# A change to a kernel

A Trainium2 kernel in raw Bass. Each change is traced through the code before it is run; then its result is given, and at the end why.

## The inputs

From the reference program:

~~~python
kernel_name = 'mk_adj_resnorm_d4_adj_r2_a78c4e'
~~~

The reference program's inputs, by name, type and shape:

~~~text
x: float32 [2048, 512]
adj: float32 [2048, 2048]
L0_gnn_W_seq: float32 [512, 512]
L0_gnn_a1: float32 [32]
L0_gnn_a2: float32 [32]
L0_gnn_W_out: float32 [512, 512]
L0_gnn_b_out: float32 [512]
L2_gnn_W1: float32 [512, 64]
L2_gnn_W2: float32 [64, 64]
L2_gnn_W3: float32 [512, 64]
L2_gnn_U1_0: float32 [512, 512]
L2_gnn_U1_1: float32 [512, 512]
L2_gnn_U2_0: float32 [512, 512]
L2_gnn_U2_1: float32 [512, 512]
L2_gnn_gamma: float32 [512]
L2_gnn_beta: float32 [512]
L3_gnn_weight: float32 [512, 512]
L3_gnn_bias: float32 [512]
~~~

## The kernel

This version passes the check below. Parts that the changes do not touch are left out, as marked.

~~~python
from contextlib import ExitStack
import numpy as np
import concourse.bass as bass
from concourse import mybir
F32 = mybir.dt.float32
F16 = mybir.dt.float16
BF16 = mybir.dt.bfloat16
ALU = mybir.AluOpType
ACT = mybir.ActivationFunctionType
AX = mybir.AxisListType
RMAX = bass.bass_isa.ReduceOp.max
DS = bass.DynSlice
P = 128
N = 2048
D = 512
NT = N // P
FT = D // P
HEADS = 16
DH = D // HEADS
DC = DH + 1
QW = 512
QT = QW // P
NQ = N // QW
DA = 64
PARTS = 3
STEPS = 2
# ... lines 27 to 35 left out
SLOTS = 2
def done(t):
    return t + 1 + SLOTS
def freed(t):
    return t + 1
def hold(eng, sem, count, held):
    eng.wait_ge(sem, count)
    eng.sem_inc(held, 1)
class Chain:
    def __init__(self, eng, sem):
        self.eng, self.sem, self.n = eng, sem, 0
        eng.sem_clear(sem)
    def add(self, ins):
        self.n += 1
        ins.then_inc(self.sem, 1)
    def link(self, ins):
        self.add(ins)
        self.eng.wait_ge(self.sem, self.n)
def copied_by_vector(nc, out, src):
    return nc.vector.tensor_scalar(out, src, 1.0, None, ALU.mult)
class Room:
    def __init__(self, nc, offset):
        self.nc, self.at = nc, offset
    def take(self, name, shape, dtype):
        size = int(np.prod(shape[1:])) * mybir.dt.size(dtype)
        t = self.nc.alloc_sbuf_tensor_at(name, shape, dtype, offset=self.at)
        self.at += (size + 31) // 32 * 32
        assert self.at <= self.nc.sbuf_usable_end, (name, self.at)
        return t
class Kept:
    def __init__(self, nc):
        room = Room(nc, (nc.sbuf_base + 31) // 32 * 32)
        self.AT = room.take("AT", [P, NT, N], BF16)
        self.ident = room.take("ident", [P, P], F32)
        self.identb = room.take("identb", [P, P], BF16)
        self.eps = room.take("eps", [P, 1], F32)
        self.rscale = room.take("rscale", [P, NT], F32)
        self.dinv = room.take("dinv", [P, NT], F32)
        self.mv = room.take("mv", [P, NT, 2], F32)
        self.pool_held = nc.alloc_semaphore("pool_held")
        self.tensor_held = nc.alloc_semaphore("tensor_held")
        self.vector_held = nc.alloc_semaphore("vector_held")
        self.scalar_held = nc.alloc_semaphore("scalar_held")
        self.start = room.at
        self.X = room.take("X", [P, NT, D], F32)
        self.parts_at = room.at
        self.X3 = room.take("X3", [P, NT, PARTS, D], BF16)
# ... lines 83 to 85 left out
def tile_rows(dram, i):
    return dram[DS(i * P, P), :]
# ... lines 88 to 91 left out
        last = nc.tensor.transpose(out[:, f, :], src[:, f * P:(f + 1) * P], ident[:])
# ... lines 93 to 95 left out
        last = nc.tensor.matmul(out, xT[:, f, :], w[:, f, :], start=first and f == 0, stop=final and f == FT - 1)
# ... lines 97 to 108 left out
def prepare_adjacency(nc, k, adjT):
    room = Room(nc, k.start)
# ... lines 111 to 129 left out
    vec = nc.alloc_semaphore("prep_vec")
    with nc.psum_tensor("ps_rowsum", [P, 512], F32) as ps, nc.psum_tensor("ps_row", [1, N], F32) as psR, \
            nc.Block() as block:
        @block.sync
        def _(sp):
            with sp.Fori(0, NT // RING) as g:
                for u in range(RING):
                    sp.wait_ge(cast_done, g * RING + u + 1)
                    sp.dma_start(raw[u][:], tile_rows(adjT, g * RING + u)).then_inc(raw_in[u], 16)
        @block.gpsimd
        def _(pool):
            nc.gpsimd.memset(k.ident[:], 0.0).then_inc(ident_made, 1)
            pool.wait_ge(ident_made, 1)
            nc.gpsimd.affine_select(out=k.ident[:], in_=k.ident[:], compare_op=ALU.not_equal, fill=1.0, base=0,
                                    pattern=[[-1, P]], channel_multiplier=1).then_inc(ident_made, 1)
            pool.wait_ge(ident_made, 2)
            nc.gpsimd.tensor_copy(k.identb[:], k.ident[:])
        @block.scalar
        def _(act):
            act.sem_inc(cast_done, RING)
            with act.Fori(0, NT // RING) as g:
                for u in range(RING):
                    t = g * RING + u
                    act.wait_ge(raw_in[u], g * 16 + 16)
                    nc.scalar.activation(k.AT[:, t, :], raw[u][:], ACT.Copy,
                                         accum_out=colsum[:, DS(t, 1)]).then_inc(cast_done, 1)
            act.wait_ge(row_summed, 1)
            nc.scalar.copy(row[:], psR[:]).then_inc(row_ready, 1)
            act.wait_ge(deg_ready, 1)
            nc.scalar.activation(root[:], deg[:], ACT.Sqrt).then_inc(root_ready, 1)
# ... lines 160 to 196 left out
        room = Room(nc, k.start)
# ... lines 198 to 206 left out
    room = Room(nc, gat.start)
# ... lines 208 to 233 left out
    vec = nc.alloc_semaphore("sc_vec")
    with ExitStack() as ctx:
        psT = [ctx.enter_context(nc.psum_tensor(f"sc_psT{u}", [P, FT, P], F32)) for u in range(SLOTS)]
        psY = [ctx.enter_context(nc.psum_tensor(f"sc_psY{u}", [P, D], F32)) for u in range(SLOTS)]
        psS = [ctx.enter_context(nc.psum_tensor(f"sc_psS{u}", [P, 512], F32)) for u in range(SLOTS)]
        block = ctx.enter_context(nc.Block())
        @block.sync
        def _(sp):
            sp.dma_start(w[:], in_blocks(W_seq)).then_inc(w_in, 16)
            sp.dma_start(a1r[:], a1.partition_broadcast(P)).then_inc(w_in, 16)
            sp.dma_start(a2r[:], a2.partition_broadcast(P)).then_inc(w_in, 16)
            with sp.Fori(0, NT // SLOTS) as g:
                for u in range(SLOTS):
                    sp.wait_ge(x_turned, freed(g * SLOTS + u))
                    sp.dma_start(xin[u][:], tile_rows(x, g * SLOTS + u)).then_inc(x_in[u], 16)
            sp.wait_ge(s1T_ready, done(NT - 1))
            sp.dma_start(s1_rows, s1T[:]).then_inc(s1_out, 16)
            sp.wait_ge(s1_out, 16)
# ... lines 252 to 304 left out
        def _(pool):
            pool.wait_ge(most_ready, 1)
            nc.gpsimd.partition_all_reduce(most_all[:], most[:], P, RMAX).then_inc(most_all_ready, 1)
# ... lines 308 to 343 left out
def lower_slope_sums(nc, k, gat):
    AT_ONCE = 4
    HC = HEADS * DC // 2
    room = Room(nc, gat.start)
    V3 = [room.take(f"lo_V3_{n}", [P, NT, 2, HC], BF16) for n in range(2)]
    assert room.at <= k.upper, (room.at, k.upper)
    room = Room(nc, k.top)
    V3.append(room.take("lo_V3_2", [P, NT, 2, HC], BF16))
    whole = [room.take(f"lo_whole{u}", [P, HEADS, DC], F32) for u in range(SLOTS)]
    rest = room.take("lo_rest", [P, HEADS * DC], F32)
    weighed = nc.alloc_semaphore("lo_weighed")
    split = nc.alloc_semaphore("lo_split")
    summed = nc.alloc_semaphore("lo_summed")
    kept = nc.alloc_semaphore("lo_kept")
    vec = nc.alloc_semaphore("lo_vec")
    with ExitStack() as ctx:
        ps = [ctx.enter_context(nc.psum_tensor(f"lo_ps{n}", [P, 2, 512], F32)) for n in range(AT_ONCE)]
        block = ctx.enter_context(nc.Block())
        @block.gpsimd
        def _(pool):
            with pool.Fori(0, NT // SLOTS) as g:
                for u in range(SLOTS):
                    t = g * SLOTS + u
                    hold(pool, split, freed(t), k.pool_held)
                    weight = gat.vl[:, DS(t, 1), :].rearrange("p a h -> p (a h)").unsqueeze(2)
                    rows = gat.seq[:, DS(t, 1), :].rearrange("p a (h d) -> p (a h) d", d=DH)
                    nc.gpsimd.tensor_tensor(whole[u][:, :, 0:DH], rows, weight.broadcast_to([P, HEADS, DH]),
                                            ALU.mult).then_inc(weighed, 1)
                    nc.gpsimd.tensor_copy(whole[u][:, :, DH:DC], weight).then_inc(weighed, 1)
        @block.vector
        def _(dve):
            dve.sem_inc(split, SLOTS)
            with dve.Fori(0, NT // SLOTS) as g:
                for u in range(SLOTS):
                    t = g * SLOTS + u
                    ch = Chain(dve, vec)
                    parts = [v[:, t, :, :].rearrange("p c n -> p (c n)") for v in V3]
                    rows = whole[u][:].rearrange("p h d -> p (h d)")
                    dve.wait_ge(weighed, t * 2 + 2)
                    ch.link(copied_by_vector(nc, parts[0], rows))
                    ch.link(nc.vector.tensor_tensor(rest[:], rows, parts[0], ALU.subtract))
                    ch.link(copied_by_vector(nc, parts[1], rest[:]))
                    nc.vector.tensor_tensor(parts[2], rest[:], parts[1], ALU.subtract).then_inc(split, 1)
                    hold(dve, split, done(t), k.vector_held)
# ... lines 388 to 412 left out
        def _(act):
            with act.Fori(0, NT // AT_ONCE) as g:
                for n in range(AT_ONCE):
                    i = g * AT_ONCE + n
                    act.wait_ge(summed, i + 1)
                    nc.scalar.copy(k.C[:, i, :, :].rearrange("p (c h) d -> p c (h d)", c=2),
                                   ps[n][:, :, 0:HC]).then_inc(kept, 1)
def attention_heads(nc, k, gat, s1_rows):
    BY_SIGMOID = 9
    BOTH = 2 * DC
    room = Room(nc, gat.start)
    B = [room.take(f"B{u}", [P, NT, QW], BF16) for u in range(SLOTS)]
    V3 = [room.take("hd_V3_0", [P, NT, PARTS * BOTH], BF16)]
    assert room.at <= k.upper, (room.at, k.upper)
    room = Room(nc, k.top)
# ... lines 428 to 440 left out
    with ExitStack() as ctx:
        ps = [ctx.enter_context(nc.psum_tensor(f"hd_ps{u}", [P, 2, 512], F32)) for u in range(SLOTS)]
        block = ctx.enter_context(nc.Block())
        @block.sync
        def _(sp):
            with sp.Fori(0, HEADS) as h:
                for q in range(NQ):
                    sp.wait_ge(masked, freed(h * NQ + q))
                    sp.dma_start(s1b[q % 2][:], s1_rows[h, q * QW:(q + 1) * QW].partition_broadcast(P)
                                 ).then_inc(s1_in[q % 2], 16)
# ... lines 451 to 466 left out
        def _(pe):
            pe.sem_inc(summed, SLOTS)
            with pe.Fori(0, HEADS // 2) as g:
                for v in range(2):
                    h = g * 2 + v
                    pe.wait_ge(v_split, h + 1)
                    for q in range(NQ):
                        pe.wait_ge(masked, done(h * NQ + q))
                        pe.wait_ge(copied, freed(h * NQ + q))
                        for i in range(QT):
                            for j in range(NT):
                                last = nc.tensor.matmul(
# ... lines 479 to 482 left out
        def _(act):
            def compare(h, q):
                act.wait_ge(s1_in[q % 2], h * (16 * NQ // 2) + 16 * (q // 2 + 1))
                hold(act, summed, freed(h * NQ + q), k.scalar_held)
                for j in range(BY_SIGMOID):
                    last = nc.scalar.activation(B[q % 2][:, j, :], s1b[q % 2][:], ACT.Sigmoid,
# ... lines 489 to 510 left out
        def _(pool):
            def split_v(h, v):
# ... lines 513 to 519 left out
                parts = [V3[v][:, :, a * BOTH:(a + 1) * BOTH] for a in range(PARTS)]
# ... lines 521 to 552 left out
def attention_output(nc, k, x, W_out, b_out):
    room = Room(nc, k.parts_at)
# ... lines 555 to 567 left out
    turned = nc.alloc_semaphore("ao_turned")
# ... lines 569 to 573 left out
    vec = nc.alloc_semaphore("ao_vec")
    with ExitStack() as ctx:
        psT = [ctx.enter_context(nc.psum_tensor(f"ao_psT{u}", [P, FT, P], F32)) for u in range(SLOTS)]
        psY = [ctx.enter_context(nc.psum_tensor(f"ao_psY{u}", [P, D], F32)) for u in range(SLOTS)]
        block = ctx.enter_context(nc.Block())
        @block.sync
        def _(sp):
            sp.dma_start(w[:], in_blocks(W_out)).then_inc(w_in, 16)
            sp.dma_start(bias[:], b_out.partition_broadcast(P)).then_inc(w_in, 16)
            with sp.Fori(0, NT // SLOTS) as g:
                for u in range(SLOTS):
                    t = g * SLOTS + u
                    sp.wait_ge(rows_ready, freed(t))
                    sp.dma_start(xin[u][:], tile_rows(x, t)).then_inc(x_in[u], 16)
# ... lines 588 to 668 left out
def sources_outside(nc, pe, ready, outs, stationary, parts):
    def source(j, start, stop):
        for sem, count in ready(j):
            pe.wait_ge(sem, count)
        for n, out in enumerate(outs):
            for p in range(PARTS):
                last = nc.tensor.matmul(out, stationary(j, n), parts[:, j, p, :], start=start and p == 0,
# ... lines 676 to 681 left out
def normalised_sum(nc, k, adj, x1):
    QUARTERS = NT // QT
    RING = 3
    room = Room(nc, k.upper)
# ... lines 686 to 691 left out
    offset = room.take("ns_offset", [P, NT], F32)
# ... lines 693 to 695 left out
    made = nc.alloc_semaphore("ns_made")
    root_ready = nc.alloc_semaphore("ns_root_ready")
    rstd_ready = nc.alloc_semaphore("ns_rstd_ready")
    x1_ready = nc.alloc_semaphore("ns_x1_ready")
    scaled = nc.alloc_semaphore("ns_scaled")
    x1_out = [nc.alloc_semaphore(f"ns_x1_out{u}") for u in range(SLOTS)]
    split = nc.alloc_semaphore("ns_split")
    summed = nc.alloc_semaphore("ns_summed")
    kept = nc.alloc_semaphore("ns_kept")
    vec = nc.alloc_semaphore("ns_vec")
    with ExitStack() as ctx:
        psG = ctx.enter_context(nc.psum_tensor("ns_psG", [P, QT, D], F32))
        ps = [ctx.enter_context(nc.psum_tensor(f"ns_ps{u}", [P, D], F32)) for u in range(SLOTS)]
        block = ctx.enter_context(nc.Block())
        @block.sync
        def _(sp):
            for q in range(QUARTERS):
                with sp.Fori(0, NT // SLOTS) as g:
                    for u in range(SLOTS):
                        t = g * SLOTS + u
                        sp.wait_ge(made, freed(t + q * NT))
                        sp.dma_start(raw[u][:], adj[DS(t * P, P), q * QW:(q + 1) * QW]).then_inc(raw_in[u], 16)
        @block.gpsimd
        def _(pool):
            pool.sem_inc(made, SLOTS)
            for q in range(QUARTERS):
                if q >= RING:
                    pool.wait_ge(summed, (q - RING + 1) * QT)
                with pool.Fori(0, NT // SLOTS) as g:
                    for u in range(SLOTS):
                        t = g * SLOTS + u
                        hold(pool, raw_in[u], g * 16 + 16 + q * 8 * NT, k.pool_held)
                        nc.gpsimd.tensor_tensor(S[q % RING][:, t, :], raw[u][:], k.AT[:, t, q * QW:(q + 1) * QW],
                                                ALU.add).then_inc(made, 1)
        @block.tensor
        def _(pe):
            last = sources_outside(nc, pe, lambda j: ((made, done(j)), (split, j + 1)),
                                   [psG[:, n, :] for n in range(QT)],
                                   lambda j, n: S[0][:, j, n * P:(n + 1) * P], k.X3)
            last.then_inc(summed, QT)
            for q in range(1, QUARTERS):
                pe.wait_ge(made, done((q + 1) * NT - 1))
                with pe.Fori(0, QT // SLOTS) as g:
                    for u in range(SLOTS):
                        t = g * SLOTS + u
                        pe.wait_ge(kept, freed(t + (q - 1) * QT))
                        sum_neighbours(nc, ps[u][:], S[q % RING], k.X3, t).then_inc(summed, 1)
        @block.scalar
        def _(act):
            nc.scalar.activation(sd[:], k.mv[:, :, 1], ACT.Sqrt, bias=k.eps[:]).then_inc(root_ready, 1)
            act.wait_ge(rstd_ready, 1)
            with act.Fori(0, NT // SLOTS) as g:
                for u in range(SLOTS):
                    t = g * SLOTS + u
                    hold(act, x1_out[u], g * 16 + 16, k.scalar_held)
                    nc.scalar.activation(rows[u][:], k.X[:, t, :], ACT.Identity, bias=offset[:, DS(t, 1)],
                                         scale=rstd[:, DS(t, 1)]).then_inc(x1_ready, 1)
                    act.wait_ge(x1_ready, t + 1)
                    act.dma_start(tile_rows(x1, t), rows[u][:]).then_inc(x1_out[u], 16)
                    nc.scalar.activation(k.X[:, t, :], k.X[:, t, :], ACT.Identity, bias=offset_dinv[:, DS(t, 1)],
                                         scale=rstd_dinv[:, DS(t, 1)]).then_inc(scaled, 1)
# ... lines 757 to 759 left out
        def _(dve):
# ... lines 761 to 771 left out
            with dve.Fori(0, NT) as t:
                ch = Chain(dve, vec)
                dve.wait_ge(scaled, t + 1)
                parts = k.X3[:, t, :, :]
# ... lines 776 to 794 left out
def sum_and_normalise(nc, k, name, base, bias_row, out, keep):
    AT_ONCE = 6
    room = Room(nc, k.upper)
    rows = [room.take(f"{name}_rows{u}", [P, D], F32) for u in range(SLOTS)]
    bias = room.take(f"{name}_bias", [P, D], F32)
    rest = room.take(f"{name}_rest", [P, D], F32)
# ... lines 801 to 807 left out
    split = nc.alloc_semaphore(f"{name}_split")
# ... lines 809 to 813 left out
    vec = nc.alloc_semaphore(f"{name}_vec")
    with ExitStack() as ctx:
        psG = ctx.enter_context(nc.psum_tensor(f"{name}_psG", [P, AT_ONCE, D], F32))
        ps = [ctx.enter_context(nc.psum_tensor(f"{name}_ps{u}", [P, D], F32)) for u in range(SLOTS)]
        block = ctx.enter_context(nc.Block())
        @block.sync
        def _(sp):
# ... lines 821 to 831 left out
            for u in range(SLOTS):
                t = NT - SLOTS + u
                sp.wait_ge(out_ready, t + 1)
                sp.dma_start(tile_rows(out, t), rows[u][:]).then_inc(rows_out[u], 16)
# ... lines 836 to 838 left out
        def _(pe):
            last = sources_outside(nc, pe, lambda j: ((split, j + 1),), [psG[:, n, :] for n in range(AT_ONCE)],
                                   lambda j, n: k.AT[:, j, n * P:(n + 1) * P], k.X3)
            last.then_inc(summed, AT_ONCE)
            for u in range(SLOTS):
                sum_neighbours(nc, ps[u][:], k.AT, k.X3, AT_ONCE + u).then_inc(summed, 1)
            with pe.Fori(0, (NT - AT_ONCE) // SLOTS - 1) as g:
                for u in range(SLOTS):
                    t = AT_ONCE + SLOTS + g * SLOTS + u
                    pe.wait_ge(added, t - SLOTS + 1)
                    sum_neighbours(nc, ps[u][:], k.AT, k.X3, t).then_inc(summed, 1)
        @block.scalar
        def _(act):
            with act.Fori(0, NT) as t:
                act.wait_ge(var_ready, t + 1)
                nc.scalar.activation(sd[:], mv[:, 1:2], ACT.Sqrt, bias=k.eps[:]).then_inc(root_ready, 1)
        @block.vector
        def _(dve):
            def finish(t, u, sum_of_tile):
# ... lines 858 to 869 left out
                if keep:
                    ch.link(normal)
                    normal = copied_by_vector(nc, k.X[:, t, :], rows[u][:])
                normal.then_inc(out_ready, 1)
            with dve.Fori(0, NT) as j:
                ch = Chain(dve, vec)
                parts = k.X3[:, j, :, :]
                ch.link(copied_by_vector(nc, parts[:, 0, :], k.X[:, j, :]))
                ch.link(nc.vector.tensor_tensor(rest[:], k.X[:, j, :], parts[:, 0, :], ALU.subtract))
                ch.link(copied_by_vector(nc, parts[:, 1, :], rest[:]))
                nc.vector.tensor_tensor(parts[:, 2, :], rest[:], parts[:, 1, :], ALU.subtract).then_inc(split, 1)
                hold(dve, split, j + 1, k.vector_held)
            if bias_row is not None:
# ... lines 883 to 889 left out
def logit_factors(nc, k, s, kT, Xf, Xa, W1, W2, W3, q_rows):
    room = Room(nc, k.after_kT)
# ... lines 892 to 894 left out
    xf = [room.take(f"lf{s}_xf{u}", [P, D], F32) for u in range(SLOTS)]
# ... lines 896 to 899 left out
    rest = room.take(f"lf{s}_rest", [P, D], F32)
    w_in = nc.alloc_semaphore(f"lf{s}_w_in")
    X_in = nc.alloc_semaphore(f"lf{s}_X_in")
    xf_in = [nc.alloc_semaphore(f"lf{s}_xf_in{u}") for u in range(SLOTS)]
    xa_in = [nc.alloc_semaphore(f"lf{s}_xa_in{u}") for u in range(SLOTS)]
    split = nc.alloc_semaphore(f"lf{s}_split")
    turned = nc.alloc_semaphore(f"lf{s}_turned")
# ... lines 907 to 912 left out
    vec = nc.alloc_semaphore(f"lf{s}_vec")
    with ExitStack() as ctx:
        psT = [ctx.enter_context(nc.psum_tensor(f"lf{s}_psT{u}", [P, FT, P], F32)) for u in range(SLOTS)]
        psK = [ctx.enter_context(nc.psum_tensor(f"lf{s}_psK{u}", [P, 512], F32)) for u in range(SLOTS)]
        psQ = [ctx.enter_context(nc.psum_tensor(f"lf{s}_psQ{u}", [P, 512], F32)) for u in range(SLOTS)]
        psR = [ctx.enter_context(nc.psum_tensor(f"lf{s}_psR{u}", [P, 512], F32)) for u in range(SLOTS)]
        block = ctx.enter_context(nc.Block())
        @block.sync
        def _(sp):
            sp.dma_start(w1[:], in_blocks(W1)).then_inc(w_in, 16)
            sp.dma_start(w3[:], in_blocks(W3)).then_inc(w_in, 16)
            sp.dma_start(w2[:], W2).then_inc(w_in, 16)
            with sp.Fori(0, NT // SLOTS) as g:
                for u in range(SLOTS):
# ... lines 927 to 934 stand in the diff
            sp.wait_ge(q2_out, 16)
            sp.wait_ge(X_in, 16)
        @block.tensor
        def _(pe):
            pe.sem_inc(turned, SLOTS)
            pe.sem_inc(kq_summed, SLOTS)
            pe.sem_inc(q2_summed, SLOTS)
            pe.wait_ge(w_in, 48)
            with pe.Fori(0, NT // SLOTS) as g:
                for u in range(SLOTS):
                    t = g * SLOTS + u
                    pe.wait_ge(xa_in[u], g * 16 + 16)
                    pe.wait_ge(xT_ready, freed(t))
                    transpose_tile(nc, psT[u], xa[u], k.ident).then_inc(turned, 1)
                for u in range(SLOTS):
                    t = g * SLOTS + u
                    pe.wait_ge(xT_ready, done(t))
                    pe.wait_ge(q0_ready, freed(t))
                    for w, ps in ((w3, psK[u]), (w1, psQ[u])):
                        for f in range(FT):
                            last = nc.tensor.matmul(ps[0:DA, 0:P], w[:, f, :], xT[u][:, f, :],
                                                    start=f == 0, stop=f == FT - 1)
                    last.then_inc(kq_summed, 1)
                for u in range(SLOTS):
                    t = g * SLOTS + u
                    pe.wait_ge(q0_ready, done(t))
                    hold(pe, q2_ready, freed(t), k.tensor_held)
                    nc.tensor.matmul(psR[u][0:DA, 0:P], w2[:], q0[u][:], start=True, stop=True).then_inc(q2_summed, 1)
        @block.scalar
        def _(act):
# ... lines 965 to 967 left out
            with act.Fori(0, NT // SLOTS) as g:
                for u in range(SLOTS):
                    t = g * SLOTS + u
                    act.wait_ge(turned, done(t))
                    act.wait_ge(kq_summed, freed(t))
                    nc.scalar.copy(xT[u][:], psT[u][:]).then_inc(xT_ready, 1)
                for u in range(SLOTS):
                    t = g * SLOTS + u
                    act.wait_ge(kq_summed, done(t))
                    nc.scalar.copy(kT[:, DS(t * P, P)], psK[u][0:DA, 0:P])
                    act.wait_ge(q2_summed, freed(t))
                    nc.scalar.copy(q0[u][:], psQ[u][0:DA, 0:P]).then_inc(q0_ready, 1)
                for u in range(SLOTS):
# ... lines 981 to 1011 stand in the diff
    mass = room.take(f"nu{s}_mass", [P, NT], F32)
    rnorm = room.take(f"nu{s}_rnorm", [P, NT], F32)
    largest8 = room.take(f"nu{s}_largest8", [P, PAIR, TOP], F32)
    sums8 = room.take(f"nu{s}_sums8", [P, PAIR, TOP], F32)
    doubts = room.take(f"nu{s}_doubts", [P, 2, PAIR], F32)
    doubts_all = room.take(f"nu{s}_doubts_all", [P, 2, PAIR], F32)
    found = room.take(f"nu{s}_found", [P, 2], F32)
    small = room.take(f"nu{s}_small", [P, 10, PAIR], F32)
    goal, low, mid, step, above, over, tmp, count, most, rest = [small[:, n, :] for n in range(10)]
    qT_in = [nc.alloc_semaphore(f"nu{s}_qT_in{u}") for u in range(SLOTS)]
    logits_summed = nc.alloc_semaphore(f"nu{s}_logits_summed")
    top_ready = nc.alloc_semaphore(f"nu{s}_top_ready")
    exp_done = nc.alloc_semaphore(f"nu{s}_exp_done")
    xf_summed = nc.alloc_semaphore(f"nu{s}_xf_summed")
    xf_copied = nc.alloc_semaphore(f"nu{s}_xf_copied")
    xf_stored = nc.alloc_semaphore(f"nu{s}_xf_stored")
# ... lines 1028 to 1042 stand in the diff
        psA = ctx.enter_context(nc.psum_tensor(f"nu{s}_psA", [P, D], F32))
        psT = [ctx.enter_context(nc.psum_tensor(f"nu{s}_psT{u}", [P, 4, P], F32)) for u in range(SLOTS)]
        block = ctx.enter_context(nc.Block())
        @block.sync
        def _(sp):
            def load_q(p):
                for a in range(PAIR):
                    t = p * PAIR + a
                    sp.wait_ge(logits_summed, freed(t))
                    sp.dma_start(qT[a][:], q_rows[:, DS(t * P, P)]).then_inc(qT_in[a], 16)
            def store_xa(p):
                for a in range(PAIR):
# ... lines 1055 to 1080 stand in the diff
            def logits(p, a):
                t = p * PAIR + a
                pe.wait_ge(qT_in[a], p * 16 + 16)
                pe.wait_ge(exp_done, t + 1)
                for c in range(NQ):
# ... lines 1086 to 1132 stand in the diff
        @block.scalar
        def _(act):
            def exponentials(p, v, a):
                t = p * PAIR + a
                act.wait_ge(logits_summed, done(t))
# ... lines 1138 to 1158 stand in the diff
            act.sem_inc(xf_copied, 1)
            act.sem_inc(xa_copied, 1)
            act.sem_inc(WT_ready, SLOTS)
# ... lines 1162 to 1187 stand in the diff
                t = p * PAIR + a
                dve.wait_ge(logits_summed, done(t))
                nc.vector.tensor_reduce(top[:, DS(t, 1)], psL[:], AX.X, ALU.max).then_inc(top_found, 1)
                dve.wait_ge(top_found, t + 1)
                nc.vector.tensor_scalar(minus_top[:, DS(t, 1)], top[:, DS(t, 1)], -1.0, None,
                                        ALU.mult).then_inc(top_ready, 1)
            def probe(ch, v):
                for a, unused in enumerate((tie, rank)):
                    ch.add(nc.vector.scalar_tensor_tensor(unused[:], E[v][a][:], mid[:, a:a + 1], E[v][a][:],
                                                          ALU.is_ge, ALU.mult, accum_out=above[:, a:a + 1]))
                dve.wait_ge(vec, ch.n)
# ... lines 1199 to 1202 left out
            def mantissa_bit(v):
                bit = Chain(dve, vec)
# ... lines 1205 to 1208 left out
            def look_inside(v):
                ch = Chain(dve, vec)
                ch.link(nc.vector.scalar_tensor_tensor(mid, step, 2.0, low, ALU.mult, ALU.add))
                for a in range(PAIR):
                    ch.link(nc.vector.scalar_tensor_tensor(inside[:], E[v][a][:], mid[:, a:a + 1], E[v][a][:],
                                                           ALU.is_lt, ALU.mult, accum_out=above[:, a:a + 1]))
                    ch.link(nc.vector.max(largest8[:, a, :], inside[:]))
                ch.link(nc.vector.tensor_tensor(tmp, above, rest, ALU.subtract))
                for a in range(PAIR):
# ... lines 1218 to 1221 left out
                ch.link(nc.vector.tensor_reduce(mid, sums8[:], AX.X, ALU.max))
# ... lines 1223 to 1225 left out
            def select(p, v, ahead=None):
                ch = Chain(dve, vec)
                dve.wait_ge(exp_done, p * PAIR + PAIR + 1)
                ch.link(nc.vector.tensor_scalar(goal, mass[:, DS(p * PAIR, PAIR)], P_TOP, None, ALU.mult))
                ch.link(nc.vector.tensor_tensor(rest, mass[:, DS(p * PAIR, PAIR)], goal, ALU.subtract))
# ... lines 1231 to 1236 left out
                if ahead is not None:
# ... lines 1238 to 1289 left out
def combine_steps(nc, k, x2, Xf, Xa, U1, U2, gamma, beta, x3):
    room = Room(nc, k.start)
# ... lines 1292 to 1308 left out
    turned = nc.alloc_semaphore("cs_turned")
# ... lines 1310 to 1316 left out
    vec = nc.alloc_semaphore("cs_vec")
    with ExitStack() as ctx:
        psT = [ctx.enter_context(nc.psum_tensor(f"cs_psT{u}", [P, FT, P], F32)) for u in range(SLOTS)]
        psY = [ctx.enter_context(nc.psum_tensor(f"cs_psY{u}", [P, D], F32)) for u in range(SLOTS)]
        block = ctx.enter_context(nc.Block())
# ... lines 1322 to 1418 left out
def support(nc, k, x3, weight):
    room = Room(nc, k.upper)
# ... lines 1421 to 1425 left out
    turned = nc.alloc_semaphore("su_turned")
# ... lines 1427 to 1429 left out
    with ExitStack() as ctx:
        psT = [ctx.enter_context(nc.psum_tensor(f"su_psT{u}", [P, FT, P], F32)) for u in range(SLOTS)]
        psY = [ctx.enter_context(nc.psum_tensor(f"su_psY{u}", [P, D], F32)) for u in range(SLOTS)]
        block = ctx.enter_context(nc.Block())
        @block.sync
        def _(sp):
            sp.dma_start(w[:], in_blocks(weight)).then_inc(w_in, 16)
            with sp.Fori(0, NT // SLOTS) as g:
                for u in range(SLOTS):
                    t = g * SLOTS + u
                    sp.wait_ge(turned, freed(t))
                    sp.dma_start(x[u][:], tile_rows(x3, t)).then_inc(x_in[u], 16)
        @block.tensor
        def _(pe):
            pe.sem_inc(turned, SLOTS)
            pe.sem_inc(projected, SLOTS)
            pe.wait_ge(w_in, 16)
            with pe.Fori(0, NT // SLOTS) as g:
                for u in range(SLOTS):
                    t = g * SLOTS + u
                    pe.wait_ge(x_in[u], g * 16 + 16)
                    pe.wait_ge(xT_ready, freed(t))
                    transpose_tile(nc, psT[u], x[u], k.ident).then_inc(turned, 1)
                for u in range(SLOTS):
                    t = g * SLOTS + u
                    pe.wait_ge(xT_ready, done(t))
                    pe.wait_ge(taken, freed(t))
                    project_tile(nc, psY[u][:], xT[u], w).then_inc(projected, 1)
        @block.scalar
        def _(act):
            act.sem_inc(xT_ready, SLOTS)
            with act.Fori(0, NT // SLOTS) as g:
                for u in range(SLOTS):
                    t = g * SLOTS + u
                    act.wait_ge(turned, done(t))
                    act.wait_ge(projected, freed(t))
                    nc.scalar.copy(xT[u][:], psT[u][:]).then_inc(xT_ready, 1)
        @block.vector
        def _(dve):
            dve.sem_inc(taken, SLOTS)
            with dve.Fori(0, NT // SLOTS) as g:
                for u in range(SLOTS):
                    t = g * SLOTS + u
                    dve.wait_ge(projected, done(t))
                    copied_by_vector(nc, k.X[:, t, :], psY[u][:]).then_inc(taken, 1)
def build(nc, x, adj, adjT, L0_gnn_W_seq, L0_gnn_a1, L0_gnn_a2, L0_gnn_W_out, L0_gnn_b_out, L2_gnn_W1, L2_gnn_W2,
          L2_gnn_W3, L2_gnn_U1_0, L2_gnn_U1_1, L2_gnn_U2_0, L2_gnn_U2_1, L2_gnn_gamma, L2_gnn_beta, L3_gnn_weight,
# ... lines 1477 to 1483 left out
    q_rows = scratch("q_rows", [DA, N])
    Xf = [x2] + [scratch(f"Xf{s + 1}", [N, D]) for s in range(STEPS)]
    Xa = [x2] + [scratch(f"Xa{s + 1}", [N, D]) for s in range(STEPS)]
    k = Kept(nc)
    gat = Gat(nc, k)
    room = Room(nc, k.upper)
    kT = room.take("kT", [DA, N], F32)
    k.after_kT = room.at
    phases = [
        lambda: prepare_adjacency(nc, k, adjT),
        lambda: attention_scores(nc, k, gat, x, L0_gnn_W_seq, L0_gnn_a1, L0_gnn_a2, s1_rows),
        lambda: lower_slope_sums(nc, k, gat),
        lambda: attention_heads(nc, k, gat, s1_rows),
        lambda: attention_output(nc, k, x, L0_gnn_W_out, L0_gnn_b_out),
# ... lines 1498 to 1506 stand in the diff
        lambda: sum_and_normalise(nc, k, "l3", x3, L3_gnn_bias, out, False),
    ]
    for phase in phases[:upto]:
        before = nc.snapshot_sems()
        phase()
        nc.clear_and_free_semaphores(nc.allocated_since(before))
        nc.all_engine_barrier()
NAMES = ["x", "adj", "adjT", "L0_gnn_W_seq", "L0_gnn_a1", "L0_gnn_a2", "L0_gnn_W_out", "L0_gnn_b_out", "L2_gnn_W1",
         "L2_gnn_W2", "L2_gnn_W3", "L2_gnn_U1_0", "L2_gnn_U1_1", "L2_gnn_U2_0", "L2_gnn_U2_1", "L2_gnn_gamma",
         "L2_gnn_beta", "L3_gnn_weight", "L3_gnn_bias"]
# ... lines 1517 to 1530 left out
~~~

## The check

Each version is built for the chip and then run in the instruction-level simulator with its race detector on. The run must end, and the outputs must be finite and agree with the reference within bounds. A version can fail by a data race, a semaphore race, a deadlock, NaN or inf, wrong values, a read of memory that it has not written, or a refusal by the build. The simulator fills memory that was never written with NaN and refuses most reads of bytes that still belong to an earlier tile.

## Change 1, to the kernel above

~~~diff
--- before.py
+++ after.py
@@ -927,8 +927,9 @@
                     t = g * SLOTS + u
                     sp.wait_ge(turned, freed(t))
                     sp.dma_start(xa[u][:], tile_rows(Xa, t)).then_inc(xa_in[u], 16)
-                    sp.wait_ge(split, freed(t))
-                    sp.dma_start(xf[u][:], tile_rows(Xf, t)).then_inc(xf_in[u], 16)
+                    if Xf is not None:
+                        sp.wait_ge(split, freed(t))
+                        sp.dma_start(xf[u][:], tile_rows(Xf, t)).then_inc(xf_in[u], 16)
             sp.dma_start(k.X[:], Xa.rearrange("(t p) d -> p t d", p=P)).then_inc(X_in, 16)
             sp.wait_ge(q2_ready, done(NT - 1))
             sp.dma_start(q_rows, q2[:]).then_inc(q2_out, 16)
@@ -981,31 +982,33 @@
                     t = g * SLOTS + u
                     act.wait_ge(q2_summed, done(t))
                     nc.scalar.copy(q2[:, DS(t * P, P)], psR[u][0:DA, 0:P]).then_inc(q2_ready, 1)
-        @block.vector
-        def _(dve):
-            dve.sem_inc(split, SLOTS)
-            with dve.Fori(0, NT // SLOTS) as g:
-                for u in range(SLOTS):
-                    t = g * SLOTS + u
-                    ch = Chain(dve, vec)
-                    dve.wait_ge(xf_in[u], g * 16 + 16)
-                    parts = k.X3[:, t, :, :]
-                    ch.link(copied_by_vector(nc, parts[:, 0, :], xf[u][:]))
-                    ch.link(nc.vector.tensor_tensor(rest[:], xf[u][:], parts[:, 0, :], ALU.subtract))
-                    ch.link(copied_by_vector(nc, parts[:, 1, :], rest[:]))
-                    nc.vector.tensor_tensor(parts[:, 2, :], rest[:], parts[:, 1, :], ALU.subtract).then_inc(split, 1)
-                    hold(dve, split, done(t), k.vector_held)
-def nucleus_step(nc, k, s, kT, q_rows, Xf_next, Xa_next):
+        if Xf is not None:
+            @block.vector
+            def _(dve):
+                dve.sem_inc(split, SLOTS)
+                with dve.Fori(0, NT // SLOTS) as g:
+                    for u in range(SLOTS):
+                        t = g * SLOTS + u
+                        ch = Chain(dve, vec)
+                        dve.wait_ge(xf_in[u], g * 16 + 16)
+                        parts = k.X3[:, t, :, :]
+                        ch.link(copied_by_vector(nc, parts[:, 0, :], xf[u][:]))
+                        ch.link(nc.vector.tensor_tensor(rest[:], xf[u][:], parts[:, 0, :], ALU.subtract))
+                        ch.link(copied_by_vector(nc, parts[:, 1, :], rest[:]))
+                        nc.vector.tensor_tensor(parts[:, 2, :], rest[:], parts[:, 1, :], ALU.subtract).then_inc(split, 1)
+                        hold(dve, split, done(t), k.vector_held)
+def nucleus_step(nc, k, s, kT, q_rows, Xa_next, Xf=None):
     room = Room(nc, k.after_kT)
     PAIR = 2
     E = [[room.take(f"nu{s}_E{v}{a}", [P, N], F32) for a in range(PAIR)] for v in range(SLOTS)]
-    WT = room.take(f"nu{s}_WT", [P, NT, P], F32)
+    WT = [room.take(f"nu{s}_WT{u}", [P, 4, P], F32) for u in range(SLOTS)]
     inside = nc.alloc_sbuf_tensor_at(f"nu{s}_inside", [P, N], F32, offset=room.at)
     tie = room.take(f"nu{s}_tie", [P, N], BF16)
     rank = room.take(f"nu{s}_rank", [P, N], F16)
     assert N * 4 == 2 * N * 2
     qT = [room.take(f"nu{s}_qT{u}", [DA, P], F32) for u in range(SLOTS)]
     xf_out = room.take(f"nu{s}_xf_out", [P, D], F32)
+    hop = room.take(f"nu{s}_hop", [P, D], F32)
     xa_out = room.take(f"nu{s}_xa_out", [P, D], F32)
     top = room.take(f"nu{s}_top", [P, NT], F32)
     minus_top = room.take(f"nu{s}_minus_top", [P, NT], F32)
@@ -1028,15 +1031,21 @@
     weights_ready = nc.alloc_semaphore(f"nu{s}_weights_ready")
     turned = nc.alloc_semaphore(f"nu{s}_turned")
     WT_ready = nc.alloc_semaphore(f"nu{s}_WT_ready")
-    xa_summed = nc.alloc_semaphore(f"nu{s}_xa_summed")
+    WT_used = nc.alloc_semaphore(f"nu{s}_WT_used")
     xa_copied = nc.alloc_semaphore(f"nu{s}_xa_copied")
     xa_stored = nc.alloc_semaphore(f"nu{s}_xa_stored")
+    hop_in = nc.alloc_semaphore(f"nu{s}_hop_in")
+    hop_split = nc.alloc_semaphore(f"nu{s}_hop_split")
+    hop_steps = nc.alloc_semaphore(f"nu{s}_hop_steps")
     vec = nc.alloc_semaphore(f"nu{s}_vec")
     top_found = nc.alloc_semaphore(f"nu{s}_top_found")
     proof_ready = nc.alloc_semaphore(f"nu{s}_proof_ready")
     proof_reduced = nc.alloc_semaphore(f"nu{s}_proof_reduced")
     NP = NT // PAIR
     GROUPS = NT // 4
+    HOP_START = (0, 1, 2, 3) if Xf else ()
+    def hops_after(p):
+        return (p * 2 + 4, p * 2 + 5) if Xf else ()
     with ExitStack() as ctx:
         psL = ctx.enter_context(nc.psum_tensor(f"nu{s}_psL", [P, N], F32))
         psF = ctx.enter_context(nc.psum_tensor(f"nu{s}_psF", [P, D], F32))
@@ -1055,26 +1064,34 @@
                     t = p * PAIR + a
                     sp.wait_ge(xa_copied, t + 2)
                     sp.dma_start(tile_rows(Xa_next, t), xa_out[:]).then_inc(xa_stored, 16)
-            def store_xf(p):
+            def store_xf(p, which=1):
                 for a in range(PAIR):
                     t = p * PAIR + a
                     sp.wait_ge(xf_copied, t + 2)
-                    sp.dma_start(tile_rows(Xf_next, t), xf_out[:]).then_inc(xf_stored, 16)
+                    sp.dma_start(tile_rows(Xf[which], t - (which - 1) * NT), xf_out[:]).then_inc(xf_stored, 16)
             sp.sem_inc(xf_stored, 16)
             sp.sem_inc(xa_stored, 16)
             for p in range(3):
                 load_q(p)
-            store_xf(0)
-            store_xf(1)
-            with sp.Fori(0, NP - 3) as g:
-                store_xa(g)
-                load_q(g + 3)
-                store_xf(g + 2)
+            for m in HOP_START:
+                store_xf(m)
+            for p in range(2):
+                store_xa(p)
+                load_q(p + 3)
+                for m in hops_after(p):
+                    store_xf(m)
+            with sp.Fori(2, NP - 3) as p:
+                store_xa(p)
+                load_q(p + 3)
+                for m in hops_after(p):
+                    store_xf(m, 2)
             store_xa(NP - 3)
-            store_xf(NP - 1)
+            for m in hops_after(NP - 3):
+                store_xf(m, 2)
             store_xa(NP - 2)
             store_xa(NP - 1)
-            sp.wait_ge(xf_stored, 16 * (NT + 1))
+            if Xf:
+                sp.wait_ge(xf_stored, 16 * (STEPS * NT + 1))
             sp.wait_ge(xa_stored, 16 * (NT + 1))
         @block.tensor
         def _(pe):
@@ -1086,47 +1103,60 @@
                     last = nc.tensor.matmul(psL[:, c * 512:(c + 1) * 512], qT[a][:], kT[:, c * 512:(c + 1) * 512],
                                             start=True, stop=True)
                 last.then_inc(logits_summed, 1)
-            def neighbours(p):
+            def neighbours(p, which=1):
                 for a in range(PAIR):
                     t = p * PAIR + a
+                    node = t - (which - 1) * NT
                     pe.wait_ge(xf_copied, t + 1)
                     for n in range(PARTS):
-                        nc.tensor.matmul(psF[:], k.identb[:], k.X3[:, t, n, :], start=n == 0, stop=False)
+                        nc.tensor.matmul(psF[:], k.identb[:], k.X3[:, node, n, :], start=n == 0, stop=False)
                     for j in range(NT):
                         for n in range(PARTS):
-                            last = nc.tensor.matmul(psF[:], k.AT[:, j, DS(t * P, P)], k.X3[:, j, n, :],
+                            last = nc.tensor.matmul(psF[:], k.AT[:, j, DS(node * P, P)], k.X3[:, j, n, :],
                                                     start=False, stop=j == NT - 1 and n == PARTS - 1)
                     last.then_inc(xf_summed, 1)
             def apply(p, v, a):
                 t = p * PAIR + a
                 pe.wait_ge(weights_ready, t + 1)
-                for c in range(GROUPS):
-                    pe.wait_ge(WT_ready, freed(t * GROUPS + c))
-                    for n in range(4):
-                        last = nc.tensor.transpose(psT[c % 2][:, n, :], E[v][a][:, (c * 4 + n) * P:(c * 4 + n + 1) * P],
-                                                   k.ident[:])
-                    last.then_inc(turned, 1)
-                pe.wait_ge(WT_ready, done(t * GROUPS + GROUPS - 1))
                 pe.wait_ge(xa_copied, t + 1)
-                for j in range(NT):
-                    last = nc.tensor.matmul(psA[:], WT[:, j, :], k.X[:, j, :], start=j == 0, stop=j == NT - 1)
-                last.then_inc(xa_summed, 1)
+                for c in range(GROUPS + 1):
+                    if c < GROUPS:
+                        pe.wait_ge(WT_ready, freed(t * GROUPS + c))
+                        for n in range(4):
+                            last = nc.tensor.transpose(psT[c % 2][:, n, :],
+                                                       E[v][a][:, (c * 4 + n) * P:(c * 4 + n + 1) * P], k.ident[:])
+                        last.then_inc(turned, 1)
+                    if c:
+                        pe.wait_ge(WT_ready, done(t * GROUPS + c - 1))
+                        for n in range(4):
+                            j = (c - 1) * 4 + n
+                            last = nc.tensor.matmul(psA[:], WT[(c - 1) % 2][:, n, :], k.X[:, j, :], start=j == 0,
+                                                    stop=j == NT - 1)
+                        last.then_inc(WT_used, 1)
+            pe.sem_inc(WT_used, SLOTS)
             pe.sem_inc(logits_summed, SLOTS)
-            pe.sem_inc(xa_summed, 1)
             logits(0, 0)
             logits(0, 1)
             logits(1, 0)
             logits(1, 1)
-            neighbours(0)
-            neighbours(1)
-            with pe.Fori(0, NP // SLOTS - 1) as g:
+            for m in HOP_START:
+                neighbours(m)
+            def pair(p, v):
+                logits(p + 2, 0)
+                apply(p, v, 0)
+                logits(p + 2, 1)
+                apply(p, v, 1)
+            for p in range(2):
+                pair(p, p)
+                for m in hops_after(p):
+                    neighbours(m)
+            with pe.Fori(1, NP // SLOTS - 1) as g:
                 for v in range(SLOTS):
-                    p = g * SLOTS + v
-                    logits(p + 2, 0)
-                    apply(p, v, 0)
-                    logits(p + 2, 1)
-                    apply(p, v, 1)
-                    neighbours(p + 2)
+                    pair(g * SLOTS + v, v)
+                    if Xf:
+                        pe.wait_ge(hop_split, NT)
+                    for m in hops_after(g * SLOTS + v):
+                        neighbours(m, 2)
             for v in range(SLOTS):
                 for a in range(PAIR):
                     apply(NP - 2 + v, v, a)
@@ -1138,21 +1168,22 @@
                 act.wait_ge(top_ready, t + 1)
                 nc.scalar.activation(E[v][a][:], psL[:], ACT.Exp, bias=minus_top[:, DS(t, 1)],
                                      accum_out=mass[:, DS(t, 1)]).then_inc(exp_done, 1)
-            def copy_xf(p):
+            def copy_xf(p, which=1):
                 for a in range(PAIR):
                     t = p * PAIR + a
+                    node = t - (which - 1) * NT
                     act.wait_ge(xf_summed, t + 1)
                     act.wait_ge(xf_stored, 16 * t + 16)
-                    nc.scalar.activation(xf_out[:], psF[:], ACT.Copy, scale=k.rscale[:, DS(t, 1)]).then_inc(xf_copied, 1)
+                    nc.scalar.activation(xf_out[:], psF[:], ACT.Copy, scale=k.rscale[:, DS(node, 1)]).then_inc(xf_copied, 1)
             def copy_weights(p, a):
                 t = p * PAIR + a
-                act.wait_ge(xa_summed, t + 1)
                 for c in range(GROUPS):
                     act.wait_ge(turned, t * GROUPS + c + 1)
-                    nc.scalar.copy(WT[:, c * 4:(c + 1) * 4, :], psT[c % 2][:]).then_inc(WT_ready, 1)
+                    act.wait_ge(WT_used, freed(t * GROUPS + c))
+                    nc.scalar.copy(WT[c % 2][:], psT[c % 2][:]).then_inc(WT_ready, 1)
             def copy_xa(p, a):
                 t = p * PAIR + a
-                act.wait_ge(xa_summed, t + 2)
+                act.wait_ge(WT_used, done(t * GROUPS + GROUPS - 1))
                 act.wait_ge(xa_stored, 16 * t + 16)
                 nc.scalar.activation(xa_out[:], psA[:], ACT.Copy, scale=rnorm[:, DS(t, 1)]).then_inc(xa_copied, 1)
             act.sem_inc(exp_done, 1)
@@ -1162,26 +1193,51 @@
             for v in range(2):
                 for a in range(PAIR):
                     exponentials(v, v, a)
-            copy_xf(0)
-            copy_xf(1)
-            with act.Fori(0, NP // SLOTS - 1) as g:
+            for m in HOP_START:
+                copy_xf(m)
+            def pair(p, v):
+                for a in range(PAIR):
+                    copy_weights(p, a)
+                    exponentials(p + 2, v, a)
+                    copy_xa(p, a)
+            for p in range(2):
+                pair(p, p)
+                for m in hops_after(p):
+                    copy_xf(m)
+            with act.Fori(1, NP // SLOTS - 1) as g:
                 for v in range(SLOTS):
-                    p = g * SLOTS + v
-                    for a in range(PAIR):
-                        copy_weights(p, a)
-                        exponentials(p + 2, v, a)
-                        copy_xa(p, a)
-                    copy_xf(p + 2)
+                    pair(g * SLOTS + v, v)
+                    for m in hops_after(g * SLOTS + v):
+                        copy_xf(m, 2)
             for p in (NP - 2, NP - 1):
                 for a in range(PAIR):
                     copy_weights(p, a)
                     copy_xa(p, a)
         @block.gpsimd
         def _(pool):
-            with pool.Fori(0, NP) as p:
+            def reduce_doubts(p):
                 hold(pool, proof_ready, p + 1, k.pool_held)
                 nc.gpsimd.partition_all_reduce(doubts_all[:].rearrange("p n a -> p (n a)"),
                                                doubts[:].rearrange("p n a -> p (n a)"), P, RMAX).then_inc(proof_reduced, 1)
+            def split_hop():
+                pool.wait_ge(xf_summed, NT)
+                pool.wait_ge(xf_stored, 16 * (NT + 1))
+                with pool.Fori(0, NT) as t:
+                    ch = Chain(pool, hop_steps)
+                    nc.gpsimd.dma_start(hop[:], tile_rows(Xf[1], t)).then_inc(hop_in, 16)
+                    hold(pool, hop_in, t * 16 + 16, k.pool_held)
+                    parts = k.X3[:, t, :, :]
+                    for n in range(PARTS - 1):
+                        ch.link(nc.gpsimd.tensor_copy(parts[:, n, :], hop[:]))
+                        ch.link(nc.gpsimd.tensor_tensor(parts[:, PARTS - 1, :] if n == PARTS - 2 else hop[:],
+                                                        hop[:], parts[:, n, :], ALU.subtract))
+                    pool.sem_inc(hop_split, 1)
+            if Xf:
+                for p in range(3):
+                    reduce_doubts(p)
+                split_hop()
+            with pool.Fori(3 if Xf else 0, NP) as p:
+                reduce_doubts(p)
         @block.vector
         def _(dve):
             def largest(p, a):
@@ -1498,9 +1554,9 @@
         lambda: normalised_sum(nc, k, adj, x1),
         lambda: sum_and_normalise(nc, k, "l1", x1, None, x2, True),
         lambda: logit_factors(nc, k, 0, kT, Xf[0], Xa[0], L2_gnn_W1, L2_gnn_W2, L2_gnn_W3, q_rows),
-        lambda: nucleus_step(nc, k, 0, kT, q_rows, Xf[1], Xa[1]),
-        lambda: logit_factors(nc, k, 1, kT, Xf[1], Xa[1], L2_gnn_W1, L2_gnn_W2, L2_gnn_W3, q_rows),
-        lambda: nucleus_step(nc, k, 1, kT, q_rows, Xf[2], Xa[2]),
+        lambda: nucleus_step(nc, k, 0, kT, q_rows, Xa[1]),
+        lambda: logit_factors(nc, k, 1, kT, None, Xa[1], L2_gnn_W1, L2_gnn_W2, L2_gnn_W3, q_rows),
+        lambda: nucleus_step(nc, k, 1, kT, q_rows, Xa[2], Xf),
         lambda: combine_steps(nc, k, x2, Xf, Xa, (L2_gnn_U1_0, L2_gnn_U1_1), (L2_gnn_U2_0, L2_gnn_U2_1),
                               L2_gnn_gamma, L2_gnn_beta, x3),
         lambda: support(nc, k, x3, L3_gnn_weight),
~~~

### Trace

1. The diff in order.
   - logit_factors: the sync `xf` load and the whole vector block are now under `if Xf is not None`.
   - nucleus_step signature: it takes `Xa_next, Xf=None`. `WT` becomes two [P,4,P] buffers and `hop` is new.
   - Semaphores: `xa_summed` is gone. `WT_used`, `hop_in`, `hop_split` and `hop_steps` are new.
   - Sync: stores and hop indices are rescheduled over both hops.
   - Tensor: `neighbours` gains `which`, `apply` interleaves transposes and products, and there is a wait on `hop_split`.
   - Scalar: `copy_xf`, `copy_weights` and `copy_xa` change their waits.
   - Pool: `split_hop` sits between reductions 2 and 3.
   - build: step 0 computes no hop, and step 1 computes both.

2. logit_factors with `None`. The removed vector block wrote X3, `split` and `rest`. The only printed wait on `split` was sync's, and it goes under the same condition. `xa` loads still wait on `turned`. Does X3 hold x2's parts on entry to nucleus step 1? logit_factors 0 writes them from Xf[0]. Nucleus step 0 touches X3 only through `neighbours` and `split_hop`, neither called there. The second logit_factors loads `k.X`, takes the rest from `k.after_kT`, and writes no X3. sum_and_normalise already uses `k.upper` beside live X3, and kT starts at `k.upper`. The parts survive.

3. Space. WT was 16*128*4 = 8192 bytes and is now 2*4*128*4 = 4096. `hop` adds 2048. The net change is -2048 bytes. `inside` (8192) still lies over `tie` plus `rank` (4096 each), which were taken right after it. PSUM is psL 4 banks, psF 1, psA 1 and psT 2, which makes 8.

4. Hop indices. HOP_START gives m = 0..3, p=0 gives 4,5 and p=1 gives 6,7, so tiles 0..15 with `which`=1. PE's `Fori(1, 3)` gives p = 2..5 and m = 8..15, so t = 16..31 and node = 0..15. Sync's `Fori(2, 5)` covers p = 2,3,4 and the line after it covers p=5. Its `load_q(p + 3)` covers 3..7 after the initial 0..2. Scalar has the same m order. The last wait is 16*(2*16+1) = 528, equal to the initial 16 plus 32 stores.

5. psF and xf_out. `neighbours` at t waits `xf_copied >= t + 1`; the initial 1 plus t copies meets this exactly. Scalar waits `xf_summed >= t+1` and `xf_stored >= 16*t+16`; sync waits `xf_copied >= t+2`. At t=16 these are 17, 17, 272 and 18. One store is in flight at a time, so a partial DMA count cannot meet another store's threshold.

6. WT ring, with n = t*4+c. Transposes wait `WT_ready >= n+1`. The initial 2 plus copies through n-2 gives n+1, so psT[c%2] is free. The product of group c-1 waits `done(n-1)` = n+2, which is 2 plus n copies, so copy n-1 has finished. Scalar's copy n waits `WT_used >= n+1`, which is 2 plus n-1 products, so the product of n-2 is finished.
   - t=0: copies 0 and 1 pass on the initial 2, and copy 2 needs 3, from product 0.
   - t=5, c=0: n=20 and the need is 21, so products through 18 are done.
   - t=15, c=3: n=63, and `copy_xa` needs 66 = 2+64.

   Could a transpose's start flag clear psA's partial sum? The Trainium skill's PSUM page confines that clear to the bank written. psA [P,512] F32 fills its own bank and psT another, so the accumulation survives.

7. psA reuse. `apply` waits `xa_copied >= t+1` before its first group, so copy_xa(t-1) has finished. Is there a cycle with scalar? Scalar runs copy_weights(p,0), exponentials(p+2,0), copy_xa(p,0), copy_weights(p,1). PE issues logits(p+2,0) before apply(p,0), and logits(p+2,1) needs its `qT` load and the exponential before it. Scalar's copy_xa(p,0) needs products already issued, and PE's apply(p,1) needs that copy. The chain moves forward. E[v][0] is overwritten only after four `turned` waits, as its transposes must be complete.

8. Pool's split. It waits `xf_summed >= 16` and `xf_stored >= 272`. Matmuls complete in program order, so all hop-1 reads of X3 are over, and Xf[1] is entirely in DRAM. PE cannot raise `xf_summed` to 17 until `hop_split >= 16`. Each trip loads `hop` and waits 16t+16 (16, 128 at t=7, 256 at t=15), with one DMA in flight. Then: parts0 = bf16(hop); hop -= parts0; parts1 = bf16(hop); parts2 = hop - parts1. These are the same three parts as the vector version. Every operation is linked, to counts 1..4, so the next DMA does not overwrite `hop` early and `sem_clear` follows a satisfied wait. The GPSIMD page's warning about consecutive Pool instructions is met by those waits. All operands are SBUF, F32 or BF16; the DMA has equal dtypes and is plain, so it is legal on GpSimd.

9. Does `pool.sem_inc(hop_split, 1)` fire early? It follows the wait on the completion of parts2, so X3 tile t has landed. PE's wait sits before each group of hop-2 `neighbours`, including the first at p=2. No reader of X3 passes it.

10. Can split_hop stall the selection, or the reverse? Reductions 0..2 come first. Proof 2 needs exponentials(2), issued in scalar's pair(0). PE reaches its `hop_split` wait only after pair(2), whose weights need reduction 2 at most. Hops 6,7 precede pair(2) on PE and scalar. Sync stores them after store_xa(1) and load_q(4), which need pair(1) only. Reduction 3 waits for split_hop, which then needs only its own DMA. If a `largest(4, a)` sits behind proof 3 on the vector engine, that merely delays pair(2). The exact place of `ahead` is not printed, but no placement makes split_hop depend on it beyond logits from pair(2), which come before PE's wait.

11. Step 0 with `Xf=None`: the hop tuples are empty, no wait on xf semaphores remains, and Pool runs 0..7. Xf[1] is first read in split_hop of step 1, after its stores. combine_steps reads both hops after the barrier. `rscale` is indexed by node and so is the AT column. Logits use only Xa, so selection is unaffected by the move.

12. Weighing: no fault follows from the steps. The riskiest new access is Pool overwriting X3 between two PE hops; it is closed by `pool.wait_ge(xf_summed, NT)` on one side and `pe.wait_ge(hop_split, NT)` on the other. The residual risks are builder treatment of the looped Pool DMA and unprinted vector lines. The forecast is a pass.

Verdict before the run: it passes the check (chance of passing: 84 in 100).

### Result

The version passed the check.

## Why change 1 passed

A near version was refused by the build:

~~~text
AssertionError: SBUF tensor nu0_xa_out_6367 at offset=227488 size=2048 overflows SBUF (229536 > 229376)
  line 1563, in build: phase()
  line 1553, in <lambda>: lambda: nucleus_step(nc, k, 0, kT, q_rows, Xa[1]),
  line 1012, in nucleus_step: xa_out = room.take(f"nu{s}_xa_out", [P, D], F32)
  line 61, in take: t = self.nc.alloc_sbuf_tensor_at(name, shape, dtype, offset=self.at)
~~~

From that version to this one:

~~~diff
--- before.py
+++ after.py
@@ -1002,5 +1002,5 @@
     PAIR = 2
     E = [[room.take(f"nu{s}_E{v}{a}", [P, N], F32) for a in range(PAIR)] for v in range(SLOTS)]
-    WT = room.take(f"nu{s}_WT", [P, NT, P], F32)
+    WT = [room.take(f"nu{s}_WT{u}", [P, 4, P], F32) for u in range(SLOTS)]
     inside = nc.alloc_sbuf_tensor_at(f"nu{s}_inside", [P, N], F32, offset=room.at)
     tie = room.take(f"nu{s}_tie", [P, N], BF16)
@@ -1032,5 +1032,5 @@
     turned = nc.alloc_semaphore(f"nu{s}_turned")
     WT_ready = nc.alloc_semaphore(f"nu{s}_WT_ready")
-    xa_summed = nc.alloc_semaphore(f"nu{s}_xa_summed")
+    WT_used = nc.alloc_semaphore(f"nu{s}_WT_used")
     xa_copied = nc.alloc_semaphore(f"nu{s}_xa_copied")
     xa_stored = nc.alloc_semaphore(f"nu{s}_xa_stored")
@@ -1119,17 +1119,21 @@
                 t = p * PAIR + a
                 pe.wait_ge(weights_ready, t + 1)
-                for c in range(GROUPS):
-                    pe.wait_ge(WT_ready, freed(t * GROUPS + c))
-                    for n in range(4):
-                        last = nc.tensor.transpose(psT[c % 2][:, n, :], E[v][a][:, (c * 4 + n) * P:(c * 4 + n + 1) * P],
-                                                   k.ident[:])
-                    last.then_inc(turned, 1)
-                pe.wait_ge(WT_ready, done(t * GROUPS + GROUPS - 1))
                 pe.wait_ge(xa_copied, t + 1)
-                for j in range(NT):
-                    last = nc.tensor.matmul(psA[:], WT[:, j, :], k.X[:, j, :], start=j == 0, stop=j == NT - 1)
-                last.then_inc(xa_summed, 1)
+                for c in range(GROUPS + 1):
+                    if c < GROUPS:
+                        pe.wait_ge(WT_ready, freed(t * GROUPS + c))
+                        for n in range(4):
+                            last = nc.tensor.transpose(psT[c % 2][:, n, :],
+                                                       E[v][a][:, (c * 4 + n) * P:(c * 4 + n + 1) * P], k.ident[:])
+                        last.then_inc(turned, 1)
+                    if c:
+                        pe.wait_ge(WT_ready, done(t * GROUPS + c - 1))
+                        for n in range(4):
+                            j = (c - 1) * 4 + n
+                            last = nc.tensor.matmul(psA[:], WT[(c - 1) % 2][:, n, :], k.X[:, j, :], start=j == 0,
+                                                    stop=j == NT - 1)
+                        last.then_inc(WT_used, 1)
+            pe.sem_inc(WT_used, SLOTS)
             pe.sem_inc(logits_summed, SLOTS)
-            pe.sem_inc(xa_summed, 1)
             logits(0, 0)
             logits(0, 1)
@@ -1174,11 +1178,11 @@
             def copy_weights(p, a):
                 t = p * PAIR + a
-                act.wait_ge(xa_summed, t + 1)
                 for c in range(GROUPS):
                     act.wait_ge(turned, t * GROUPS + c + 1)
-                    nc.scalar.copy(WT[:, c * 4:(c + 1) * 4, :], psT[c % 2][:]).then_inc(WT_ready, 1)
+                    act.wait_ge(WT_used, freed(t * GROUPS + c))
+                    nc.scalar.copy(WT[c % 2][:], psT[c % 2][:]).then_inc(WT_ready, 1)
             def copy_xa(p, a):
                 t = p * PAIR + a
-                act.wait_ge(xa_summed, t + 2)
+                act.wait_ge(WT_used, done(t * GROUPS + GROUPS - 1))
                 act.wait_ge(xa_stored, 16 * t + 16)
                 nc.scalar.activation(xa_out[:], psA[:], ACT.Copy, scale=rnorm[:, DS(t, 1)]).then_inc(xa_copied, 1)
~~~

The tightest place is SBUF in `nucleus_step`. This is a space rule, and it comes from the message: a tensor may not end above 229376 bytes per partition. The change adds `hop`, 2048 bytes, just before `xa_out`. The near version had `hop` but kept `WT` at [P, NT, P] F32, which is 16 * 128 * 4 = 8192 bytes. Its `xa_out` began at 227488 and ended at 229536, 160 bytes too high.

The line `WT = [room.take(f"nu{s}_WT{u}", [P, 4, P], F32) for u in range(SLOTS)]` takes 2 * 2048 = 4096 bytes. By that arithmetic `xa_out` starts at 223392 and ends at 225440, leaving 3936 bytes for the small tensors after it.

Half the memory holds only two of the four groups, so each buffer is refilled within a tile. `act.wait_ge(WT_used, freed(t * GROUPS + c))` lets copy n = t * GROUPS + c start only after product n-2. `pe.wait_ge(WT_ready, done(t * GROUPS + c - 1))` holds each product for its own copy. The near run stopped in the build, so it shows only what the smaller `WT` prevents. A kernel with the small `WT` and without these waits was not run.

The trace in hindsight. The forecast was right. Step 3 decided the space: `WT` from 8192 to 4096, `hop` plus 2048, net -2048. It formed no total, and the near message shows why the sign mattered: with the old `WT` and the same `hop`, `xa_out` ended 160 bytes over. Step 6 closed the reuse of the two `WT` buffers.

Two details are false, and neither bears on the forecast. Step 1 says that `copy_xf` changes its waits, but the diff keeps both of its waits and changes only the index of `k.rscale`. Step 2 calls sync's the only printed wait on `split`, but `hold(dve, split, done(t), k.vector_held)` in the vector block is another; it goes under the same condition. Step 10 rested partly on unprinted lines, the place of `ahead` in the vector block. The result settles that doubt for the simulator, along with the builder's handling of the looped Pool DMA and the unprinted vector lines named in step 12. Behaviour on the chip was not run.

To carry over. When a change adds a buffer to a nearly full SBUF region and shrinks another to pay for it, sum both in bytes. Then check that each refill of the smaller ring waits for the last product that read that buffer.
